# A change to a kernel

A Trainium2 kernel in Tile for eight cores. Each change is traced through the code before it is run; then its result is given, and at the end why.

## The inputs

From the reference program:

~~~python
kernel_name = 'mk_decoder_preln_d1_seqx_r8_8889a7'
~~~

The reference program's inputs, by name, type and shape, before any split over the cores:

~~~text
x: bfloat16 [8, 256, 256]
ctx_2048: bfloat16 [8, 1601, 256]
L0_attn_Wq: bfloat16 [256, 2048]
L0_attn_Wk: bfloat16 [256, 512]
L0_attn_Wv: bfloat16 [256, 512]
L0_attn_Wo: bfloat16 [2048, 256]
L0_xattn_q_w: bfloat16 [256, 256]
L0_xattn_q_b: bfloat16 [256]
L0_xattn_k_w: bfloat16 [256, 256]
L0_xattn_k_b: bfloat16 [256]
L0_xattn_v_w: bfloat16 [256, 256]
L0_xattn_v_b: bfloat16 [256]
L0_xattn_k_img_w: bfloat16 [256, 256]
L0_xattn_k_img_b: bfloat16 [256]
L0_xattn_v_img_w: bfloat16 [256, 256]
L0_xattn_v_img_b: bfloat16 [256]
L0_xattn_o_w: bfloat16 [256, 256]
L0_xattn_o_b: bfloat16 [256]
L0_xattn_norm_q_w: bfloat16 [256]
L0_xattn_norm_k_w: bfloat16 [256]
L0_xattn_norm_k_img_w: bfloat16 [256]
L0_ffn_Wr: bfloat16 [256, 8]
L0_ffn_Wg: bfloat16 [8, 256, 256]
L0_ffn_Wu: bfloat16 [8, 256, 256]
L0_ffn_Wd: bfloat16 [8, 256, 256]
~~~

## The kernel

This version passes the check below.

~~~python
from concourse import mybir
from concourse.masks import make_identity
F32 = mybir.dt.float32
BF16 = mybir.dt.bfloat16
I32 = mybir.dt.int32
ACTF = mybir.ActivationFunctionType
ALU = mybir.AluOpType
AX = mybir.AxisListType
CORES = ("core_a", "core_b", "hbm")
N_CTX = 1601
NT = 13
D = 256
def input_shard_spec():
    return {"x": (CORES, None, None), "ctx_2048": (CORES, None, None)}
def rows_of(t):
    return min(128, N_CTX - t * 128)
def interleave(main, fill, per):
    acc = 0.0
    for _ in main:
        acc += per
        while acc >= 1.0:
            acc -= 1.0
            next(fill, None)
    for _ in fill:
        pass
def kernel(tc, ins, outs):
    nc = tc.nc
    out = outs[0]
    V, S, T, G = nc.vector, nc.scalar, nc.tensor, nc.gpsimd
    with (
        tc.sbuf_pool(name="w", bufs=1) as wp,
        tc.sbuf_pool(name="t", bufs=2) as tp,
        tc.psum_pool(name="ps", bufs=1) as pp,
    ):
        def W(shape, dt, name):
            return wp.tile(shape, dt, name=name, tag=name)
        def TMP(shape, dt, tag, bufs=None):
            return tp.tile(shape, dt, name=tag, tag=tag, bufs=bufs)
        NB = {"mm": 3, "s": 2, "acc": 1}
        def PS(shape, dt=F32, tag="mm"):
            return pp.tile(shape, dt, name="ps_" + tag, tag=tag, bufs=NB[tag])
        with tc.block(schedule_with_timeline_sim=True):
            def wload(eng, name, shape, src):
                t = W(shape, BF16, name)
                eng.dma_start(out=t[:], in_=src)
                return t
            x_in = [wload(nc.sync, "x_in0", [128, D], ins["x"][0, 0:128])]
            x_in.append(wload(nc.sync, "x_in1", [128, D], ins["x"][0, 128:256]))
            wk = wload(nc.scalar, "wk", [128, 2, 512], ins["L0_attn_Wk"][:, :].rearrange("(c p) n -> p c n", p=128))
            wq = W([128, 2, 2048], BF16, "wq")
            wq_r = ins["L0_attn_Wq"][:, :].rearrange("(c p) n -> p c n", p=128)
            xw = {}
            def load_xw(eng, nm):
                xw[nm] = wload(eng, "xw_" + nm, [128, 2, D], ins[f"L0_xattn_{nm}_w"][:, :].rearrange("(c p) n -> p c n", p=128))
            nc.sync.dma_start(out=wq[:, :, 0:1024], in_=wq_r[:, :, 0:1024])
            nc.scalar.dma_start(out=wq[:, :, 1024:2048], in_=wq_r[:, :, 1024:2048])
            wv = wload(nc.sync, "wv", [128, 2, 512], ins["L0_attn_Wv"][:, :].rearrange("(c p) n -> p c n", p=128))
            load_xw(nc.scalar, "k_img")
            load_xw(nc.scalar, "q")
            wo = W([128, 16, D], BF16, "wo")
            wo_r = ins["L0_attn_Wo"][:, :].rearrange("(h p) n -> p h n", p=128)
            nc.sync.dma_start(out=wo[:, 0:8], in_=wo_r[:, 0:8])
            load_xw(nc.scalar, "k")
            ctx = W([128, NT, D], BF16, "ctx")
            ctx_img = ins["ctx_2048"][0, 0:256].rearrange("(t p) d -> p t d", p=128)
            ctx_txt = ins["ctx_2048"][0, 257:1537].rearrange("(t p) d -> p t d", p=128)
            nc.sync.dma_start(out=ctx[:, 0:2, :], in_=ctx_img)
            nc.sync.dma_start(out=wo[:, 8:16], in_=wo_r[:, 8:16])
            nc.sync.dma_start(out=ctx[0:64, 12, :], in_=ins["ctx_2048"][0, 1537:1601])
            nc.sync.dma_start(out=ctx[64:65, 12, :], in_=ins["ctx_2048"][0, 256:257])
            pcol_b, pcol = {}, {}
            for nm in ("k_img_b", "norm_k_img_w", "k_b", "norm_k_w", "norm_q_w"):
                pcol_b[nm] = wload(nc.sync, "pb_" + nm, [128, 2], ins["L0_xattn_" + nm][:].rearrange("(c p) -> p c", p=128))
            load_xw(nc.sync, "v_img")
            load_xw(nc.sync, "v")
            nc.sync.dma_start(out=ctx[:, 2:6, :], in_=ctx_txt[:, 0:4])
            nc.sync.dma_start(out=ctx[:, 6:12, :], in_=ctx_txt[:, 4:10])
            load_xw(nc.sync, "o")
            mw = {}
            for nm in ("Wg", "Wu", "Wd"):
                mw[nm] = wload(nc.sync, "mw_" + nm, [128, 8, 2, D], ins["L0_ffn_" + nm][:, :, :].rearrange("e (c p) f -> p e c f", p=128))
            ident = W([128, 128], BF16, "ident")
            make_identity(nc, ident[:])
            ones = W([128, 128], BF16, "ones")
            G.memset(ones[:], 1.0)
            mk0 = W([128, 2, 64], BF16, "mk0")
            G.memset(mk0[:], 0.0)
            G.affine_select(out=mk0[:, 0], in_=mk0[:, 0], pattern=[[1, 64]], base=0, channel_multiplier=-1, compare_op=ALU.is_ge, fill=-1e30)
            G.affine_select(out=mk0[:, 1], in_=mk0[:, 1], pattern=[[-1, 64]], base=-1, channel_multiplier=1, compare_op=ALU.is_ge, fill=-1e30)
            G.affine_select(out=mk0[:, 1], in_=mk0[:, 1], pattern=[[1, 64]], base=64, channel_multiplier=-1, compare_op=ALU.is_ge, fill=-1e30)
            mk1 = W([128, 64], BF16, "mk1")
            G.affine_select(out=mk1[:], in_=ones[:, 0:64], pattern=[[-1, 64]], base=-1, channel_multiplier=1, compare_op=ALU.is_ge, fill=0.0)
            G.affine_select(out=mk1[:], in_=mk1[:], pattern=[[1, 64]], base=64, channel_multiplier=-1, compare_op=ALU.is_ge, fill=0.0)
            vw = W([128, 3, 4, 129], BF16, "vw")
            G.memset(vw[:, :, :, 128:129], 1.0)
            brow = {}
            for nm in ("q", "o"):
                brow[nm] = W([128, D], BF16, "br_" + nm)
                G.memset(brow[nm][:], 0.0)
                G.dma_start(out=brow[nm][0:1, :], in_=ins[f"L0_xattn_{nm}_b"][:].unsqueeze(0))
            vcol = [wload(G, "vc_" + nm, [128, 2], ins[f"L0_xattn_{nm}_b"][:].rearrange("(c p) -> p c", p=128)) for nm in ("v_img", "v")]
            wr = wload(G, "wr", [128, 2, 8], ins["L0_ffn_Wr"][:, :].rearrange("(c p) e -> p c e", p=128))
            onesrow = W([128, 128], BF16, "onesrow")
            G.memset(onesrow[:], 0.0)
            for r in (0, 32, 64):
                G.memset(onesrow[r : r + 1, :], 1.0)
            pz = [W([128, 1152], BF16, f"pz{i}") for i in range(2)]
            for t in pz:
                G.memset(t[:].bitcast(F32), 0.0)
            for nm in pcol_b:
                pcol[nm] = W([128, 2], F32, "pf_" + nm)
                G.tensor_copy(out=pcol[nm][:], in_=pcol_b[nm][:])
            for nm in ("k_img", "k"):
                pcol[nm + "_bw"] = W([128, 2], F32, f"bw_{nm}")
                G.tensor_tensor(out=pcol[nm + "_bw"][:], in0=pcol[nm + "_b"][:], in1=pcol[f"norm_{nm}_w"][:], op=ALU.mult)
            wq4 = W([128, 2], F32, "wq4")
            G.tensor_scalar(out=wq4[:], in0=pcol["norm_q_w"][:], scalar1=0.25, scalar2=None, op0=ALU.mult)
            hm = W([128, 8, 128], BF16, "hm")
            G.memset(hm[:], 1.0)
            G.affine_select(out=hm[:], in_=hm[:], pattern=[[-16, 8], [0, 128]], base=0, channel_multiplier=1, compare_op=ALU.is_ge, fill=0.0)
            G.affine_select(out=hm[:], in_=hm[:], pattern=[[16, 8], [0, 128]], base=15, channel_multiplier=-1, compare_op=ALU.is_ge, fill=0.0)
            vbl = W([128, 2, 2, 128], BF16, "vbl")
            G.memset(vbl[:].bitcast(F32), 0.0)
            for i in range(2):
                for col in (32, 64):
                    G.tensor_copy(out=vbl[:, i, :, col : col + 1], in_=vcol[i][:].unsqueeze(2))
            vaug = W([128, NT, 16, 17], BF16, "vaug")
            G.memset(vaug[:, :, :, 16:17], 1.0)
            neghalf = W([128, 4], F32, "neghalf")
            G.memset(neghalf[:], -0.5)
            def rsqrt(v, n, tag):
                y = TMP([128, n], F32, tag + "_y")
                gate["pow"] = G.tensor_tensor(out=y[:], in0=v, in1=neghalf[:, 0:n], op=ALU.pow).ins
                return y
            def rsqrt_v(v256, tag):
                y = TMP([128, 1], F32, tag + "_y")
                z = TMP([128, 1], F32, tag + "_z")
                a = TMP([128, 1], F32, tag + "_a")
                V.tensor_scalar(out=y[:].bitcast(I32), in0=v256.bitcast(I32), scalar1=-0.5, scalar2=float(0x5F3759DF), op0=ALU.mult, op1=ALU.add)
                src = y
                for k, dst in ((3.0, z), (12.0, y)):
                    V.scalar_tensor_tensor(out=a[:], in0=src[:], scalar=v256, in1=src[:], op0=ALU.mult, op1=ALU.mult)
                    V.scalar_tensor_tensor(out=dst[:], in0=a[:], scalar=-k, in1=src[:], op0=ALU.add, op1=ALU.mult)
                    src = dst
                return y
            def ln_stats(src, mv, st_tag):
                st = TMP([128, 6], F32, st_tag)
                V.bn_stats(out=st[:], in_=src)
                V.bn_aggr(out=mv, in_=st[:])
            def ln_apply(src, mean, r, dst, tag, ptag="mm", eng="v"):
                xn = TMP([128, D], BF16, tag + "_xn")
                i = V.tensor_scalar(out=xn[:], in0=src, scalar1=mean, scalar2=r, op0=ALU.subtract, op1=ALU.mult)
                gate["xn"] = i.ins
                pt = PS([128, 2, 128], BF16, tag=ptag)
                for c in range(2):
                    T.transpose(out=pt[:, c, :], in_=xn[:, c * 128 : (c + 1) * 128], identity=ident[:])
                (S.copy if eng == "s" else V.tensor_copy)(out=dst, in_=pt[:])
            def layernorm_T(src, dst, tag, ptag="mm", eng="v"):
                mv = TMP([128, 2], F32, tag + "_mv")
                ln_stats(src, mv[:], tag + "_st")
                v = TMP([128, 1], F32, tag + "_v")
                if tag == "ln1":
                    V.tensor_scalar(out=v[:], in0=mv[:, 1:2], scalar1=1e-5, scalar2=256.0, op0=ALU.add, op1=ALU.mult)
                    r = rsqrt_v(v[:], tag)
                else:
                    V.tensor_scalar(out=v[:], in0=mv[:, 1:2], scalar1=1e-5, scalar2=None, op0=ALU.add)
                    r = rsqrt(v[:], 1, tag)
                ln_apply(src, mv[:, 0:1], r[:], dst, tag, ptag, eng)
            def warm(n, cols=512):
                p = PS([128, 512], tag="acc")
                dummy(p[:, 0:cols], n, wz[:, 0:cols])
            def dummy(dst, n, rhs):
                for i in range(n):
                    T.matmul(out=dst, lhsT=wz[:, 0:128], rhs=rhs, start=True, stop=True, skip_group_check=True)
            wz = W([128, 512], BF16, "wz")
            V.memset(wz[:], 0.0)
            warm(4)
            s0 = [PS([128, 2, 4, 128], tag="s") for _ in range(2)]
            for s_ in s0:
                for k2 in range(2):
                    T.matmul(out=s_[:, k2], lhsT=ident[:], rhs=mk0[:].rearrange("p b q -> p (b q)").unsqueeze(1).to_broadcast([128, 4, 128]), start=True, stop=False)
            zrec = W([128, 2, 48], F32, "zrec")
            x1 = W([128, 2, D], F32, "x1")
            xnT = W([128, 2, 256], BF16, "xnT")
            qT = W([128, 16, 256], BF16, "qT")
            kTw = W([128, 4, 256], BF16, "kTw")
            attnT = W([128, 2, 16, 128], BF16, "attnT")
            gate = {"dve": None}
            layernorm_T(x_in[0][:], xnT[:, :, 0:128], "ln1", "acc")
            with tc.issue_after(gate["xn"]):
                layernorm_T(x_in[1][:], xnT[:, :, 128:256], "ln1", "mm", "s")
            def win_attn1():
                def scores(kv):
                    s = PS([128, 2, 4, 64])
                    for b in range(2):
                        k0 = 64 * (1 + b)
                        T.matmul(out=s[:, b], lhsT=kTw[:, kv, k0 : k0 + 128], rhs=qT[:, 4 * kv : 4 * kv + 4, 64 * (2 + b) : 64 * (3 + b)], start=True, stop=True)
                    pr = pz[kv % 2]
                    live = pr[:].rearrange("p (b x) -> p b x", b=2)[:, :, 0:512].rearrange("p b (h q) -> p b h q", q=128)[:, :, :, 0:64]
                    S.activation(out=live, in_=s[:], func=ACTF.Exp, scale=1.0 / 128)
                    for b in range(2):
                        V.tensor_tensor(out=live[:, b], in0=live[:, b], in1=mk1[:].unsqueeze(1).to_broadcast([128, 4, 64]), op=ALU.mult)
                    return pr
                def values(kv, pr):
                    on = TMP([128, 4, 128], BF16, "won")
                    for hh in range(2):
                        o = PS([128, 2, 129])
                        for i in range(2):
                            h = 2 * hh + i
                            for b in range(2):
                                T.matmul(out=o[:, i, :], lhsT=pr[:, 512 * b + 128 * h : 512 * b + 128 * h + 128], rhs=vw[:, 1 + b, kv, :], start=b == 0, stop=b == 1)
                        rec = zrec[:, 1, 4 * kv + 2 * hh : 4 * kv + 2 * hh + 2].unsqueeze(2)
                        V.reciprocal(out=rec, in_=o[:, :, 128:129])
                        V.tensor_tensor(out=on[:, 2 * hh : 2 * hh + 2, :], in0=o[:, :, 0:128], in1=rec.to_broadcast([128, 2, 128]), op=ALU.mult)
                        yield
                    tr = PS([128, 4, 128], BF16)
                    for h in range(4):
                        T.transpose(out=tr[:, h, :], in_=on[:, h, :], identity=ident[:])
                    V.tensor_copy(out=attnT[:, 1, 4 * kv : 4 * kv + 4, :], in_=tr[:])
                    yield
                prs = [scores(0)]
                yield
                for kv in range(4):
                    if kv < 3:
                        prs.append(scores(kv + 1))
                        yield
                    yield from values(kv, prs[kv])
                y = PS([128, D])
                for h in range(16):
                    T.matmul(out=y[:], lhsT=attnT[:, 1, h, :], rhs=wo[:, h, :], start=h == 0, stop=h == 15)
                    if h % 4 == 3:
                        yield
                V.tensor_tensor(out=x1[:, 1, :], in0=y[:], in1=x_in[1][:], op=ALU.add)
                yield
            def win_attn0():
                p = PS([128, 4, 128], tag="acc")
                for kv in range(4):
                    for c in range(2):
                        T.matmul(out=p[:, kv, :], lhsT=wk[:, c, kv * 128 : (kv + 1) * 128], rhs=xnT[:, c, 0:128], start=c == 0, stop=c == 1)
                S.copy(out=kTw[:, :, 0:128], in_=p[:])
                for hb in range(4):
                    p = PS([128, 4, 128], tag="mm" if hb < 3 else "acc")
                    for j in range(4):
                        h = 4 * hb + j
                        for c in range(2):
                            T.matmul(out=p[:, j, :], lhsT=wq[:, c, h * 128 : (h + 1) * 128], rhs=xnT[:, c, 0:128], start=c == 0, stop=c == 1)
                    (S.copy if hb % 2 == 0 else V.tensor_copy)(out=qT[:, 4 * hb : 4 * hb + 4, 0:128], in_=p[:])
                prs = []
                for kk in range(2):
                    s = s0[kk]
                    for k2 in range(2):
                        kv = 2 * kk + k2
                        T.matmul(out=s[:, k2], lhsT=kTw[:, kv, 0:128], rhs=qT[:, 4 * kv : 4 * kv + 4, 0:128], start=False, stop=True)
                    pr = TMP([128, 2, 4, 128], BF16, "wp0")
                    S.activation(out=pr[:], in_=s[:], func=ACTF.Exp, scale=1.0 / 128)
                    prs.append(pr)
                    if kk == 0:
                        p = PS([128, 512], tag="acc")
                        for c in range(2):
                            T.matmul(out=p[:], lhsT=xnT[:, c, 0:128], rhs=wv[:, c, :], start=c == 0, stop=c == 1)
                        V.tensor_copy(out=vw[:, 0, :, 0:128], in_=p[:].rearrange("p (k d) -> p k d", k=4))
                transpose_w("k_img", "v")
                transpose_w("q")
                transpose_w("k")
                for kv in range(4):
                    pr = prs[kv // 2][:, kv % 2]
                    o = PS([128, 2, 512], tag="s")
                    ov = o[:, :, 0:258].rearrange("p a (i d) -> p a i d", d=129)
                    for h in range(4):
                        i = T.matmul(out=ov[:, h // 2, h % 2, :], lhsT=pr[:, h], rhs=vw[:, 0, kv, :], start=True, stop=True)
                    if kv == 3:
                        gate["pe"] = i.ins
                    rec = zrec[:, 0, 4 * kv : 4 * kv + 4].rearrange("p (a i) -> p a i", a=2).unsqueeze(3)
                    V.reciprocal(out=rec, in_=ov[:, :, :, 128:129])
                    on = TMP([128, 4, 128], BF16, "won0")
                    gate["dve"] = V.tensor_tensor(out=on[:].rearrange("p (a i) d -> p a i d", a=2), in0=ov[:, :, :, 0:128], in1=rec.to_broadcast([128, 2, 2, 128]), op=ALU.mult).ins
                    tr = PS([128, 4, 128], BF16)
                    for h in range(4):
                        T.transpose(out=tr[:, h, :], in_=on[:, h, :], identity=ident[:])
                    S.copy(out=attnT[:, 0, 4 * kv : 4 * kv + 4, :], in_=tr[:])
                y = PS([128, D], tag="acc")
                for h in range(16):
                    T.matmul(out=y[:], lhsT=attnT[:, 0, h, :], rhs=wo[:, h, :], start=h == 0, stop=h == 15)
                V.tensor_tensor(out=x1[:, 0, :], in0=y[:], in1=x_in[0][:], op=ALU.add)
            wT = {}
            ctxT = W([128, 2, NT * 128], BF16, "ctxT")
            kT = W([128, 2, NT * 128], BF16, "kT")
            ksq = W([128, 2, NT * 128], BF16, "ksq")
            rks = {}
            woP = W([128, 2, D], BF16, "woP")
            def transpose_w(nm, eng="s"):
                dst = W([128, 2, D], BF16, "wT_" + nm)
                pt = PS([128, 2, D], BF16)
                for c in range(2):
                    for o in range(2):
                        T.transpose(out=pt[:, c, o * 128 : (o + 1) * 128], in_=xw[nm][:, o, c * 128 : (c + 1) * 128], identity=ident[:])
                (S.copy if eng == "s" else V.tensor_copy)(out=dst[:], in_=pt[:])
                wT[nm] = dst
            def ctx_T(t0, n, eng="v"):
                pt = PS([128, 2, 512], BF16)
                w = min(n * 128, N_CTX - t0 * 128)
                for c in range(2):
                    for i in range(n):
                        r = rows_of(t0 + i)
                        T.transpose(out=pt[:, c, i * 128 : i * 128 + r], in_=ctx[:r, t0 + i, c * 128 : (c + 1) * 128], identity=ident[:r, :r])
                (S.copy if eng == "s" else V.tensor_copy)(out=ctxT[:, :, t0 * 128 : t0 * 128 + w], in_=pt[:, :, 0:w])
            def k_cols(a, b, nm, eng="v"):
                bias, wn = pcol[nm + "_b"], pcol[f"norm_{nm}_w"]
                for m in range(2):
                    p = PS([128, 512])
                    for c in range(2):
                        T.matmul(out=p[:, 0 : b - a], lhsT=wT[nm][:, c, m * 128 : (m + 1) * 128], rhs=ctxT[:, c, a:b], start=c == 0, stop=c == 1)
                    k, sq, ps = kT[:, m, a:b], ksq[:, m, a:b], p[:, 0 : b - a]
                    if eng == "v":
                        kb = TMP([128, 512], BF16, "kb")[:, 0 : b - a]
                        V.tensor_scalar(out=kb, in0=ps, scalar1=bias[:, m : m + 1], scalar2=None, op0=ALU.add)
                        V.tensor_tensor(out=sq, in0=kb, in1=kb, op=ALU.mult)
                        V.tensor_scalar(out=k, in0=kb, scalar1=wn[:, m : m + 1], scalar2=None, op0=ALU.mult)
                    else:
                        S.activation(out=k, in_=ps, func=ACTF.Identity, scale=wn[:, m : m + 1], bias=pcol[nm + "_bw"][:, m : m + 1])
                        S.activation(out=sq, in_=ps, func=ACTF.Square, bias=bias[:, m : m + 1])
            def k_norm(ts):
                n = len(ts)
                p = PS([128, NT])
                for i, t in enumerate(ts):
                    r = rows_of(t)
                    for m in range(2):
                        T.matmul(out=p[:r, i : i + 1], lhsT=ksq[:, m, t * 128 : t * 128 + r], rhs=ones[:, 0:1], start=m == 0, stop=m == 1)
                sq = W([128, n], F32, f"ssq{ts[0]}")
                f = n - (ts[-1] == NT - 1)
                if f < n:
                    V.memset(sq[:], 1.0)
                    V.tensor_scalar(out=sq[:65, f:n], in0=p[:65, f:n], scalar1=1.0 / 256, scalar2=1e-6, op0=ALU.mult, op1=ALU.add)
                V.tensor_scalar(out=sq[:, 0:f], in0=p[:, 0:f], scalar1=1.0 / 256, scalar2=1e-6, op0=ALU.mult, op1=ALU.add)
                r = rsqrt(sq[:], n, f"rk{ts[0]}")
                for i, t in enumerate(ts):
                    rks[t] = r[:, i : i + 1]
            def v_tile(t, eng="v"):
                p = PS([128, D])
                parts = [(0, rows_of(t), "v_img" if t < 2 else "v")] if t < NT - 1 else [(0, 64, "v"), (64, 65, "v_img")]
                for a, b, nm in parts:
                    for c in range(2):
                        T.matmul(out=p[a:b], lhsT=ctxT[:, c, t * 128 + a : t * 128 + b], rhs=wT[nm][:, c, :], start=c == 0, stop=c == 1)
                r = rows_of(t)
                (S.copy if eng == "s" else V.tensor_copy)(out=vaug[:r, t, :, 0:16], in_=p[:r].rearrange("p (h d) -> p h d", d=16))
            def ctx_first():
                ctx_T(0, 2)
                ctx_T(12, 1)
                yield
                k_cols(0, 256, "k_img", "s")
                yield
                k_cols(1536, 1600, "k", "s")
                k_cols(1600, 1601, "k_img", "s")
                yield
            def win1_proj():
                tok = slice(128, 256)
                p = PS([128, 2, 512], tag="s")
                pk = p[:, 0].rearrange("p (k t) -> p k t", k=4)
                for kv in range(4):
                    for c in range(2):
                        T.matmul(out=pk[:, kv, :], lhsT=wk[:, c, kv * 128 : (kv + 1) * 128], rhs=xnT[:, c, tok], start=c == 0, stop=c == 1)
                S.copy(out=kTw[:, :, tok], in_=pk)
                q = PS([128, 2, 512], tag="s")
                for vi, dst in ((1, p[:, 1]), (2, q[:, 0])):
                    for c in range(2):
                        T.matmul(out=dst, lhsT=xnT[:, c, 64 * vi : 64 * vi + 128], rhs=wv[:, c, :], start=c == 0, stop=c == 1)
                    S.copy(out=vw[:, vi, :, 0:128], in_=dst.rearrange("p (k d) -> p k d", k=4))
                yield
                p = PS([128, 2, 512], tag="s")
                for hb, dst in enumerate((q[:, 1], p[:, 0], p[:, 1], None)):
                    if hb == 3:
                        dst = PS([128, 2, 512], tag="s")[:, 0]
                    dst = dst.rearrange("p (j t) -> p j t", j=4)
                    for j in range(4):
                        h = 4 * hb + j
                        for c in range(2):
                            T.matmul(out=dst[:, j, :], lhsT=wq[:, c, h * 128 : (h + 1) * 128], rhs=xnT[:, c, tok], start=c == 0, stop=c == 1)
                    S.copy(out=qT[:, 4 * hb : 4 * hb + 4, tok], in_=dst)
                yield
            def ctx_second():
                transpose_w("v_img", "v")
                transpose_w("v", "v")
                yield
                for t in (0, 1):
                    v_tile(t)
                    yield
                v_tile(12)
                yield
                ctx_T(2, 4)
                yield
                k_cols(256, 768, "k")
                yield
                k_norm((2, 3, 4, 5))
                yield
            def ctx_rest():
                for t in (2, 3):
                    v_tile(t)
                    yield
                ctx_T(6, 4)
                yield
                k_cols(768, 1280, "k")
                yield
                k_norm((6, 7, 8, 9))
                yield
                for t in range(4, 8):
                    v_tile(t)
                    yield
                ctx_T(10, 2)
                yield
                k_cols(1280, 1536, "k")
                yield
                k_norm((10, 11))
                yield
                for t in range(8, 12):
                    v_tile(t)
                    yield
                pt = PS([128, 2, D], BF16)
                for c in range(2):
                    for o in range(2):
                        T.transpose(out=pt[:, c, o * 128 : (o + 1) * 128], in_=xw["o"][:, o, c * 128 : (c + 1) * 128], identity=ident[:])
                V.tensor_copy(out=woP[:], in_=pt[:])
                yield
                p = PS([128, D])
                for i in range(2):
                    for c in range(2):
                        T.matmul(out=p[:], lhsT=vbl[:, i, c, :], rhs=woP[:, c, :], start=i + c == 0, stop=i + c == 2)
                for r in (32, 64):
                    V.tensor_copy(out=brow["o"][r : r + 1, :], in_=p[r : r + 1])
                V.tensor_tensor(out=brow["o"][64:65, :], in0=p[64:65], in1=brow["o"][64:65, :], op=ALU.subtract)
                yield
            x2 = W([128, 2, D], F32, "x2")
            def feature_major(ob, nm):
                pt = PS([128, 2, 128], BF16)
                for c in range(2):
                    T.transpose(out=pt[:, c, :], in_=ob[:, 8 * c : 8 * c + 8, :].rearrange("p h d -> p (h d)"), identity=ident[:])
                oT = TMP([128, 2, 128], BF16, nm)
                V.tensor_copy(out=oT[:], in_=pt[:])
                return oT
            def o_proj(g, os):
                y = PS([128, D])
                T.matmul(out=y[:], lhsT=onesrow[:], rhs=brow["o"][:], start=True, stop=False)
                for i, o in enumerate(os):
                    for c in range(2):
                        T.matmul(out=y[:], lhsT=o[:, c, :], rhs=woP[:, c, :], start=False, stop=c == 1 and o is os[-1])
                V.tensor_tensor(out=x2[:, g, :], in0=y[:], in1=x1[:, g, :], op=ALU.add)
            def q_head(g, tag):
                xt = TMP([128, 2, 128], BF16, "xn2T")
                layernorm_T(x1[:, g, :], xt[:], "ln2", tag)
                p = PS([128, D], tag=tag)
                T.matmul(out=p[:], lhsT=onesrow[:], rhs=brow["q"][:], start=True, stop=False)
                for c in range(2):
                    T.matmul(out=p[:], lhsT=xt[:, c, :], rhs=wT["q"][:, c, :], start=False, stop=c == 1)
                if g == 0:
                    dummy(PS([128, 512], tag="s")[:, 0:256], 8, xt[:])
                sq = TMP([128, D], F32, "qsq")
                qs = TMP([128, 1], F32, "qss")
                S.activation(out=sq[:], in_=p[:], func=ACTF.Square, accum_out=qs[:])
                V.tensor_scalar(out=qs[:], in0=qs[:], scalar1=1.0 / 256, scalar2=1e-6, op0=ALU.mult, op1=ALU.add)
                rq = rsqrt(qs[:], 1, "rq")
                gate["rq"] = gate["pow"]
                qn = TMP([128, D], BF16, "qn")
                V.tensor_scalar(out=qn[:], in0=p[:], scalar1=rq[:], scalar2=None, op0=ALU.mult)
                pt = PS([128, 2, 128], BF16, tag=tag)
                for c in range(2):
                    T.transpose(out=pt[:, c, :], in_=qn[:, c * 128 : (c + 1) * 128], identity=ident[:])
                qs_ = TMP([128, 2, 128], BF16, "qs_")
                qp = TMP([128, 2, 8, 128], BF16, "qp")
                for c in range(2):
                    V.tensor_scalar(out=qs_[:, c, :], in0=pt[:, c, :], scalar1=wq4[:, c : c + 1], scalar2=None, op0=ALU.mult)
                    for a, b in ((0, 4), (4, 8)) if c == 0 else ((0, 8),):
                        V.tensor_tensor(out=qp[:, c, a:b], in0=hm[:, a:b], in1=qs_[:, c, :].unsqueeze(1).to_broadcast([128, b - a, 128]), op=ALU.mult)
                return qp
            def xattn(g):
                qp = q_head(g, "acc" if g == 0 else "mm")
                yield
                st = {}
                def finish(nm):
                    acc = st["acc"]
                    k = 16 if nm == "oiT" else 32
                    rec = zrec[:, g, k : k + 16].unsqueeze(2)
                    V.reciprocal(out=rec, in_=acc[:, :, 16:17])
                    ob = TMP([128, 16, 16], BF16, "ob")
                    V.tensor_tensor(out=ob[:], in0=acc[:, :, 0:16], in1=rec.to_broadcast([128, 16, 16]), op=ALU.mult)
                    return feature_major(ob, nm)
                def av(vt, lo, hi, pr, c, first, last):
                    if first and c == 0:
                        st["acc"] = PS([128, 16, 17], tag="acc")
                    for j in range(8):
                        h = 8 * c + j
                        T.matmul(
                            out=st["acc"][:, h, :],
                            lhsT=pr[lo:hi, j, :],
                            rhs=vaug[lo:hi, vt, h, :],
                            start=first and h == 0,
                            stop=last,
                            skip_group_check=True,
                        )
                def av_steps(t, half, prs):
                    if t == NT - 1:
                        av(t, 64, 65, prs[t, half], half, False, True)
                        if half == 1:
                            st["oi"] = finish("oiT")
                            for hf in range(2):
                                av(t, 0, 64, prs[t, hf], hf, True, False)
                    else:
                        av(t, 0, 128, prs[t, half], half, t == 0, t == NT - 2)
                units = [(t, half) for t in (0, 1, NT - 1, *range(2, NT - 1)) for half in range(2)]
                prs = {}
                for u, (t, c) in enumerate(units):
                    rows = rows_of(t)
                    s = PS([128, 8, 128], tag="s")
                    for b in range(2):
                        gate["score"] = T.matmul(out=s[:rows, 4 * b : 4 * b + 4, :], lhsT=kT[:, c, t * 128 : t * 128 + rows], rhs=qp[:, c, 4 * b : 4 * b + 4, :], start=True, stop=True).ins
                    pr = TMP([128, 8, 128], BF16, "pr", bufs=6)
                    prs[t, c] = pr
                    S.activation(out=pr[:rows], in_=s[:rows], func=ACTF.Exp, scale=rks[t][:rows])
                    if u >= 2:
                        av_steps(*units[u - 2], prs)
                    yield
                for u in (-2, -1):
                    av_steps(*units[u], prs)
                if g == 1:
                    p = PS([128, 512], tag="s")
                    dummy(p[:], 3, prs[units[-1]][:, 0:4, :])
                ot = finish("otT")
                o_proj(g, [st["oi"], ot])
                if g == 1:
                    S.activation(out=TMP([128, 1], F32, "pre")[:], in_=prs[units[-1]][:, 0, 0:1], func=ACTF.Silu)
                    dummy(p[:, 0:256], 20, ot[:])
                yield
            o_sb0 = W([128, D + 2], BF16, "o_sb0")
            G.memset(o_sb0[:, D : D + 2], 0.0)
            o_sb1 = W([128, D], BF16, "o_sb1")
            def moe(g):
                last = g == 1
                xt = TMP([128, 2, 128], BF16, "xn3T")
                layernorm_T(x2[:, g, :], xt[:], "ln3")
                yield
                p = PS([128, 8])
                for c in range(2):
                    T.matmul(out=p[:], lhsT=xt[:, c, :], rhs=wr[:, c, :], start=c == 0, stop=c == 1)
                lg = TMP([128, 8], F32, "lg")
                V.tensor_copy(out=lg[:], in_=p[:])
                m8 = TMP([128, 8], F32, "m8")
                V.max(out=m8[:], in_=lg[:])
                th = TMP([128, 2], F32, "rth")
                V.tensor_tensor(out=th[:, 0:1], in0=m8[:, 0:1], in1=m8[:, 1:2], op=ALU.subtract)
                S.activation(out=th[:, 0:1], in_=th[:, 0:1], func=ACTF.Tanh, scale=0.5)
                V.tensor_scalar(out=th[:, 1:2], in0=th[:, 0:1], scalar1=-0.5, scalar2=0.5, op0=ALU.mult, op1=ALU.add)
                wa = TMP([128, 8], F32, "wa")
                w8 = TMP([128, 8], F32, "w8")
                V.tensor_scalar(out=wa[:], in0=lg[:], scalar1=m8[:, 0:1], scalar2=th[:, 0:1], op0=ALU.is_ge, op1=ALU.mult)
                V.tensor_scalar(out=w8[:], in0=lg[:], scalar1=m8[:, 1:2], scalar2=th[:, 1:2], op0=ALU.is_ge, op1=ALU.mult)
                V.tensor_tensor(out=w8[:], in0=w8[:], in1=wa[:], op=ALU.add)
                if not last:
                    V.tensor_scalar(out=w8[:], in0=w8[:], scalar1=0.5, scalar2=None, op0=ALU.mult)
                yield
                acc = x2[:, g, :]
                if last:
                    def gate_up(e):
                        p = PS([128, 2, 2, 2, 128], tag="s")
                        for i in range(2):
                            for u, nm_ in enumerate(("Wg", "Wu")):
                                for f in range(2):
                                    for c in range(2):
                                        T.matmul(out=p[:, i, u, f, :], lhsT=mw[nm_][:, e + i, c, f * 128 : (f + 1) * 128], rhs=xt[:, c, :], start=c == 0, stop=c == 1)
                        return p
                    def hidden(p, single):
                        gs = TMP([128, 2, 2, 128], BF16, "gs2")
                        hh = TMP([128, 2, 2, 128], BF16, "hh2")
                        for sl in (slice(0, 1), slice(1, 2)) if single else (slice(0, 2),):
                            S.activation(out=gs[:, sl], in_=p[:, sl, 0], func=ACTF.Silu)
                            V.tensor_tensor(out=hh[:, sl], in0=p[:, sl, 1], in1=gs[:, sl], op=ALU.mult)
                        return hh
                    def down(e, hh):
                        y = PS([128, 2, D])
                        for i in range(2):
                            for f in range(2):
                                T.matmul(out=y[:, i], lhsT=hh[:, i, f, :], rhs=mw["Wd"][:, e + i, f, :], start=f == 0, stop=f == 1)
                        for i in range(2):
                            V.scalar_tensor_tensor(out=(o_sb1[:] if e + i == 7 else acc), in0=y[:, i], scalar=w8[:, e + i : e + i + 1], in1=acc, op0=ALU.mult, op1=ALU.add)
                    ps = [gate_up(0), gate_up(2)]
                    for e in (0, 2, 4, 6):
                        hh = hidden(ps[e // 2], e in (0, 6))
                        down(e, hh)
                        if e < 4:
                            ps.append(gate_up(e + 4))
                    yield
                    return
                for e in range(8):
                    p = PS([128, 2, 2, 128])
                    for u, nm_ in enumerate(("Wg", "Wu")):
                        for f in range(2):
                            for c in range(2):
                                T.matmul(out=p[:, u, f, :], lhsT=mw[nm_][:, e, c, f * 128 : (f + 1) * 128], rhs=xt[:, c, :], start=c == 0, stop=c == 1)
                    gs = TMP([128, 2, 128], BF16, "gs")
                    th = TMP([128, 2, 128], BF16, "th")
                    S.activation(out=th[:], in_=p[:, 0], func=ACTF.Tanh, scale=0.5)
                    V.scalar_tensor_tensor(out=gs[:], in0=th[:], scalar=1.0, in1=p[:, 0], op0=ALU.add, op1=ALU.mult)
                    hh = TMP([128, 2, 128], BF16, "hh")
                    V.tensor_tensor(out=hh[:], in0=p[:, 1], in1=gs[:], op=ALU.mult)
                    yield
                    y = PS([128, D])
                    for f in range(2):
                        T.matmul(out=y[:], lhsT=hh[:, f, :], rhs=mw["Wd"][:, e, f, :], start=f == 0, stop=f == 1)
                    V.scalar_tensor_tensor(out=(o_sb0[:, 0:D] if e == 7 else acc), in0=y[:], scalar=w8[:, e : e + 1], in1=acc, op0=ALU.mult, op1=ALU.add)
                    yield
            SAFE_LO, SAFE_HI = 1e-30, 1e20
            def unsafe(g):
                ok = TMP([128, 48], F32, "ok")
                V.tensor_scalar(out=ok[:], in0=zrec[:, g], scalar1=SAFE_LO, scalar2=None, op0=ALU.is_ge)
                V.scalar_tensor_tensor(out=ok[:], in0=zrec[:, g], scalar=SAFE_HI, in1=ok[:], op0=ALU.is_le, op1=ALU.mult)
                cnt = TMP([128, 1], F32, "okn")
                V.tensor_reduce(out=cnt[:], in_=ok[:], axis=AX.X, op=ALU.add)
                cb = TMP([128, 1], BF16, "okb")
                V.tensor_copy(out=cb[:], in_=cnt[:])
                p = PS([128, 1])
                T.matmul(out=p[0:1], lhsT=cb[:], rhs=ones[:, 0:1], start=True, stop=True)
                bad = o_sb0[0:1, D : D + 1] if g == 0 else W([1, 1], I32, "bad1")[:]
                if g == 0:
                    V.tensor_scalar(out=bad, in0=p[0:1], scalar1=128.0 * 48, scalar2=None, op0=ALU.is_lt)
                else:
                    V.scalar_tensor_tensor(out=bad, in0=p[0:1], scalar=128.0 * 48, in1=o_sb0[0:1, D : D + 1], op0=ALU.is_lt, op1=ALU.max)
                return bad
            def flag_of(bad, engines=mybir.ALL_ENGINES):
                return nc.values_load(bad, engines=engines, min_val=0, max_val=1, skip_runtime_bounds_check_because="a comparison result")
            def neg_max(s_, tag):
                m = TMP([128, 1], F32, tag)
                V.tensor_reduce(out=m[:], in_=s_, axis=AX.X, op=ALU.max)
                return m
            def slow_window(g):
                tok = slice(128 * g, 128 * g + 128)
                nk = 128 * (g + 1)
                for h in range(16):
                    kv = h // 4
                    p = PS([128, 256])
                    T.matmul(out=p[:, 0:nk], lhsT=qT[:, h, tok], rhs=kTw[:, kv, 0:nk], start=True, stop=True)
                    s_ = TMP([128, 256], F32, "sl_s")[:, 0:nk]
                    V.tensor_scalar(out=s_, in0=p[:, 0:nk], scalar1=1.0 / 128, scalar2=None, op0=ALU.mult)
                    G.affine_select(out=s_, in_=s_, pattern=[[-1, nk]], base=128 * g, channel_multiplier=1, compare_op=ALU.is_ge, fill=-3e38)
                    G.affine_select(out=s_, in_=s_, pattern=[[1, nk]], base=63 - 128 * g, channel_multiplier=-1, compare_op=ALU.is_ge, fill=-3e38)
                    m = neg_max(s_, "sl_m")
                    V.tensor_scalar(out=m[:], in0=m[:], scalar1=-1.0, scalar2=None, op0=ALU.mult)
                    pr = TMP([128, 256], BF16, "sl_p")
                    z = TMP([128, 1], F32, "sl_z")
                    S.activation(out=pr[:, 0:nk], in_=s_, func=ACTF.Exp, bias=m[:], accum_out=z[:])
                    V.reciprocal(out=z[:], in_=z[:])
                    pt = PS([128, 2, 128], BF16)
                    prT = TMP([128, 2, 128], BF16, "sl_pT")
                    for i in range(g + 1):
                        T.transpose(out=pt[:, i, :], in_=pr[:, 128 * i : 128 * i + 128], identity=ident[:])
                    V.tensor_copy(out=prT[:, 0 : g + 1], in_=pt[:, 0 : g + 1])
                    o = PS([128, 128])
                    for i in range(g + 1):
                        T.matmul(out=o[:], lhsT=prT[:, i, :], rhs=vw[:, 2 * i, kv, 0:128], start=i == 0, stop=i == g)
                    on = TMP([128, 128], BF16, "sl_on")
                    V.tensor_scalar(out=on[:], in0=o[:], scalar1=z[:], scalar2=None, op0=ALU.mult)
                    pt = PS([128, 128], BF16)
                    T.transpose(out=pt[:], in_=on[:], identity=ident[:])
                    V.tensor_copy(out=attnT[:, g, h, :], in_=pt[:])
                y = PS([128, D])
                for h in range(16):
                    T.matmul(out=y[:], lhsT=attnT[:, g, h, :], rhs=wo[:, h, :], start=h == 0, stop=h == 15)
                V.tensor_tensor(out=x1[:, g, :], in0=y[:], in1=x_in[g][:], op=ALU.add)
            def slow_cross(g):
                qp = q_head(g, "mm")
                rkb = ctxT[:].rearrange("p c k -> p (c k)").bitcast(F32)
                idf = TMP([128, 128], F32, "sl_id", bufs=1)
                V.tensor_copy(out=idf[:], in_=ident[:])
                onf = TMP([128, 128], F32, "sl_one", bufs=1)
                V.memset(onf[:], 1.0)
                for t in range(NT):
                    r = rows_of(t)
                    dg = TMP([128, 128], F32, "sl_dg")
                    V.tensor_scalar(out=dg[:r, 0:r], in0=idf[:r, 0:r], scalar1=rks[t][:r], scalar2=None, op0=ALU.mult)
                    p = PS([128, 128])
                    T.matmul(out=p[:, 0:r], lhsT=onf[:r, :], rhs=dg[:r, 0:r], start=True, stop=True)
                    V.tensor_copy(out=rkb[:, t * 128 : t * 128 + r], in_=p[:, 0:r])
                of = TMP([128, 16, 16], F32, "sl_o", bufs=1)
                for h in range(16):
                    c, j = h // 8, h % 8
                    s_ = ctx[:].rearrange("p t d -> p (t d)").bitcast(F32)
                    for a in range(0, N_CTX, 512):
                        b = min(a + 512, N_CTX)
                        p = PS([128, 512])
                        T.matmul(out=p[:, 0 : b - a], lhsT=qp[:, c, j, :], rhs=kT[:, c, a:b], start=True, stop=True)
                        V.tensor_tensor(out=s_[:, a:b], in0=p[:, 0 : b - a], in1=rkb[:, a:b], op=ALU.mult)
                    mi = neg_max(s_[:, 0:256], "sl_m")
                    V.tensor_tensor(out=mi[:], in0=mi[:], in1=s_[:, 1600:1601], op=ALU.max)
                    mt = neg_max(s_[:, 256:1600], "sl_mt")
                    for m in (mi, mt):
                        V.tensor_scalar(out=m[:], in0=m[:], scalar1=-1.0, scalar2=None, op0=ALU.mult)
                    pr = ksq[:, 0]
                    z = TMP([128, 3], F32, "sl_xz")
                    for k, (a, b, m) in enumerate(((0, 256, mi), (1600, 1601, mi), (256, 1600, mt))):
                        S.activation(out=pr[:, a:b], in_=s_[:, a:b], func=ACTF.Exp, bias=m[:], accum_out=z[:, k : k + 1])
                    V.tensor_tensor(out=z[:, 0:1], in0=z[:, 0:1], in1=z[:, 1:2], op=ALU.add)
                    V.reciprocal(out=z[:], in_=z[:])
                    prT = ksq[:, 1].rearrange("p (t q) -> p t q", q=128)
                    for t0 in range(0, NT, 4):
                        pt = PS([128, 4, 128], BF16)
                        n = min(4, NT - t0)
                        r = rows_of(t0 + n - 1)
                        for i in range(n):
                            ri = rows_of(t0 + i)
                            T.transpose(out=pt[:ri, i, :], in_=pr[:, (t0 + i) * 128 : (t0 + i) * 128 + ri], identity=ident[:])
                        V.tensor_copy(out=prT[:r, t0 : t0 + n, :], in_=pt[:r, 0:n, :])
                    L = NT - 1
                    o = PS([128, 16])
                    for k, (t, a, b) in enumerate(((0, 0, 128), (1, 0, 128), (L, 64, 65))):
                        T.matmul(out=o[:], lhsT=prT[a:b, t, :], rhs=vaug[a:b, t, h, 0:16], start=k == 0, stop=k == 2)
                    V.tensor_scalar(out=of[:, h, :], in0=o[:], scalar1=z[:, 0:1], scalar2=None, op0=ALU.mult)
                    o = PS([128, 16])
                    for t in range(2, NT):
                        b = 128 if t < L else 64
                        T.matmul(out=o[:], lhsT=prT[0:b, t, :], rhs=vaug[0:b, t, h, 0:16], start=t == 2, stop=t == L)
                    V.scalar_tensor_tensor(out=of[:, h, :], in0=o[:], scalar=z[:, 2:3], in1=of[:, h, :], op0=ALU.mult, op1=ALU.add)
                ob = TMP([128, 16, 16], BF16, "ob")
                V.tensor_copy(out=ob[:], in_=of[:])
                o_proj(g, [feature_major(ob, "otT")])
            every = [W([128, 8, D + 2 * (g == 0)], BF16, f"every{g}") for g in range(2)]
            any0 = W([1, 1], I32, "any0")
            def gather(g):
                ev, src = every[g], (o_sb0 if g == 0 else o_sb1)
                with tc.collective(replica_groups=[list(range(8))], shared_outs=[ev[:]], sems=1) as cc:
                    (recv,) = cc.sems
                    cc.remote_dma_broadcast_einops(ev[:], src[:], remote_sem=recv, repeat="R p f -> S p R f")
                    cc.wait_inc(recv, 16, acquire=[ev[:]])
                nc.sync.dma_start(out=out[:, g * 128 : (g + 1) * 128, :].rearrange("r p d -> p r d"), in_=ev[:, :, 0:D])
            win_attn0()
            with tc.issue_after(gate["pe"]), tc.issue_after(gate["dve"]):
                for _ in ctx_first():
                    pass
                k_norm((0, 1, 12))
            with tc.issue_after(gate["pe"]):
                for _ in win1_proj():
                    pass
            a0, a1 = xattn(0), xattn(1)
            next(a0)
            w1 = win_attn1()
            for _ in range(6):
                next(w1)
            second = ctx_second()
            next(second)
            next(a0)
            with tc.issue_after(gate["score"]):
                for _ in range(3):
                    next(second)
            def ctx_fill():
                for _ in second:
                    yield
                    if next(w1, 1) is None:
                        yield
                rest = ctx_rest()
                for _ in rest:
                    yield
                    for _ in range(3):
                        if next(w1, 1) is None:
                            yield
                next(a1)
            interleave(a0, ctx_fill(), 2.8)
            unsafe(0)
            for _ in range(8):
                next(a1)
            interleave(a1, moe(0), 1.0)
            bad1 = unsafe(1)
            gather(0)
            m1 = moe(1)
            next(m1)
            next(m1)
            V.tensor_reduce(out=any0[:], in_=every[0][0:1, :, D : D + 1].rearrange("p r o -> p (r o)"), axis=AX.X, op=ALU.max)
            for _ in m1:
                pass
        with tc.If(flag_of(bad1) != 0, preferred_fallthrough_block=False):
            for g in range(2):
                slow_window(g)
                slow_cross(g)
                for _ in moe(g):
                    pass
        gather(1)
        again = flag_of(any0[:], engines=[mybir.EngineType.Pool, mybir.EngineType.SP])
        for arm in tc.Switch({mybir.EngineType.Pool: again, mybir.EngineType.SP: again}, 2):
            if arm == 1:
                gather(0)
~~~

## The check

Each version is built for the chip and then run in the instruction-level simulator with its race detector on. The run must end, and the outputs must be finite and agree with the reference within bounds. A version can fail by a data race, a semaphore race, a deadlock, NaN or inf, wrong values, a read of memory that it has not written, or a refusal by the build. The simulator fills memory that was never written with NaN and refuses most reads of bytes that still belong to an earlier tile. Tile gives a tile its slot at its first write; tiles of one tag take their slots in the order in which the code first writes them, while other ready work may be reordered; a deadlock over slots is found when the kernel is built.

## Change 1, to the kernel above

~~~diff
--- before.py
+++ after.py
@@ -1,3 +1,4 @@
+from itertools import islice
 from concourse import mybir
 from concourse.masks import make_identity
 F32 = mybir.dt.float32
@@ -36,7 +37,7 @@
             return wp.tile(shape, dt, name=name, tag=name)
         def TMP(shape, dt, tag, bufs=None):
             return tp.tile(shape, dt, name=tag, tag=tag, bufs=bufs)
-        NB = {"mm": 3, "s": 2, "acc": 1}
+        NB = {"mm": 2, "s": 2, "acc": 1, "acc1": 1}
         def PS(shape, dt=F32, tag="mm"):
             return pp.tile(shape, dt, name="ps_" + tag, tag=tag, bufs=NB[tag])
         with tc.block(schedule_with_timeline_sim=True):
@@ -188,7 +189,7 @@
             gate = {"dve": None}
             layernorm_T(x_in[0][:], xnT[:, :, 0:128], "ln1", "acc")
             with tc.issue_after(gate["xn"]):
-                layernorm_T(x_in[1][:], xnT[:, :, 128:256], "ln1", "mm", "s")
+                layernorm_T(x_in[1][:], xnT[:, :, 128:256], "ln1", "acc1", "s")
             def win_attn1():
                 def scores(kv):
                     s = PS([128, 2, 4, 64])
@@ -239,7 +240,7 @@
                         T.matmul(out=p[:, kv, :], lhsT=wk[:, c, kv * 128 : (kv + 1) * 128], rhs=xnT[:, c, 0:128], start=c == 0, stop=c == 1)
                 S.copy(out=kTw[:, :, 0:128], in_=p[:])
                 for hb in range(4):
-                    p = PS([128, 4, 128], tag="mm" if hb < 3 else "acc")
+                    p = PS([128, 4, 128], tag=("mm", "mm", "acc1", "acc")[hb])
                     for j in range(4):
                         h = 4 * hb + j
                         for c in range(2):
@@ -393,7 +394,7 @@
                 k_norm((2, 3, 4, 5))
                 yield
             def ctx_rest():
-                for t in (2, 3):
+                for t in range(2, 6):
                     v_tile(t)
                     yield
                 ctx_T(6, 4)
@@ -402,7 +403,7 @@
                 yield
                 k_norm((6, 7, 8, 9))
                 yield
-                for t in range(4, 8):
+                for t in (6, 7):
                     v_tile(t)
                     yield
                 ctx_T(10, 2)
@@ -484,7 +485,7 @@
                     return feature_major(ob, nm)
                 def av(vt, lo, hi, pr, c, first, last):
                     if first and c == 0:
-                        st["acc"] = PS([128, 16, 17], tag="acc")
+                        st["acc"] = PS([128, 16, 17], tag="acc1" if g == 1 else "acc")
                     for j in range(8):
                         h = 8 * c + j
                         T.matmul(
@@ -495,23 +496,27 @@
                             stop=last,
                             skip_group_check=True,
                         )
+                L = NT - 1
+                order = (0, 1, L, *range(2, L)) if g == 0 else (*range(6, L), *range(2, 6), L, 0, 1)
+                parts = {"oiT": (64, 65), "otT": (0, 64)}
+                nms = ("oiT", "otT") if g == 0 else ("otT", "oiT")
                 def av_steps(t, half, prs):
-                    if t == NT - 1:
-                        av(t, 64, 65, prs[t, half], half, False, True)
+                    if t == L:
+                        av(t, *parts[nms[0]], prs[t, half], half, False, True)
                         if half == 1:
-                            st["oi"] = finish("oiT")
+                            st[nms[0]] = finish(nms[0])
                             for hf in range(2):
-                                av(t, 0, 64, prs[t, hf], hf, True, False)
+                                av(t, *parts[nms[1]], prs[t, hf], hf, True, False)
                     else:
-                        av(t, 0, 128, prs[t, half], half, t == 0, t == NT - 2)
-                units = [(t, half) for t in (0, 1, NT - 1, *range(2, NT - 1)) for half in range(2)]
+                        av(t, 0, 128, prs[t, half], half, t == order[0], t == order[-1])
+                units = [(t, half) for t in order for half in range(2)]
                 prs = {}
                 for u, (t, c) in enumerate(units):
                     rows = rows_of(t)
                     s = PS([128, 8, 128], tag="s")
                     for b in range(2):
                         gate["score"] = T.matmul(out=s[:rows, 4 * b : 4 * b + 4, :], lhsT=kT[:, c, t * 128 : t * 128 + rows], rhs=qp[:, c, 4 * b : 4 * b + 4, :], start=True, stop=True).ins
-                    pr = TMP([128, 8, 128], BF16, "pr", bufs=6)
+                    pr = TMP([128, 8, 128], BF16, "pr", bufs=8)
                     prs[t, c] = pr
                     S.activation(out=pr[:rows], in_=s[:rows], func=ACTF.Exp, scale=rks[t][:rows])
                     if u >= 2:
@@ -522,8 +527,8 @@
                 if g == 1:
                     p = PS([128, 512], tag="s")
                     dummy(p[:], 3, prs[units[-1]][:, 0:4, :])
-                ot = finish("otT")
-                o_proj(g, [st["oi"], ot])
+                ot = finish(nms[1])
+                o_proj(g, [st[nms[0]], ot])
                 if g == 1:
                     S.activation(out=TMP([128, 1], F32, "pre")[:], in_=prs[units[-1]][:, 0, 0:1], func=ACTF.Silu)
                     dummy(p[:, 0:256], 20, ot[:])
@@ -746,23 +751,26 @@
             with tc.issue_after(gate["score"]):
                 for _ in range(3):
                     next(second)
-            def ctx_fill():
-                for _ in second:
-                    yield
-                    if next(w1, 1) is None:
+            rest = ctx_rest()
+            def fill_a():
+                for fill in (second, islice(rest, 7)):
+                    for _ in fill:
                         yield
-                rest = ctx_rest()
-                for _ in rest:
-                    yield
-                    for _ in range(3):
-                        if next(w1, 1) is None:
-                            yield
+                        for _ in range(2):
+                            if next(w1, 1) is None:
+                                yield
+                for _ in w1:
+                    yield
                 next(a1)
-            interleave(a0, ctx_fill(), 2.8)
+            def both():
+                for _ in range(12):
+                    yield next(a0)
+                    yield next(a1)
+                yield from a0
+            interleave(islice(a0, 13), fill_a(), 2.0)
+            interleave(both(), rest, 0.6)
             unsafe(0)
-            for _ in range(8):
-                next(a1)
-            interleave(a1, moe(0), 1.0)
+            interleave(a1, moe(0), 1.3)
             bad1 = unsafe(1)
             gather(0)
             m1 = moe(1)
~~~

### Trace

1. Hunks in order.
- `islice` import.
- `NB`: "mm" 3 to 2 slots, new PSUM tag "acc1" with 1 slot.
- Second `ln1` transpose tile: "mm" to "acc1".
- `win_attn0` q tiles: tags mm, mm, acc1, acc.
- `ctx_rest`: `v_tile` 2..5 first, then 6, 7 after `k_norm((6, 7, 8, 9))`.
- `av`: g=1 accumulates in "acc1".
- `order`, `parts`, `nms`: g=1 runs t = 6..11, 2..5, 12, 0, 1, text first.
- "pr" `bufs` 6 to 8.
- Final `finish(nms[1])`, `o_proj`.
- New driver: `fill_a`, `both`, three `interleave` calls.

2. PSUM. "mm" at most 2 KiB (1 bank) x 2, "s" 4 KiB (2 banks) x 2, "acc" 1, "acc1" 1 ([128,4,128] fp32 = 2048 B). Total 2+4+1+1 = 8 banks, the same as the old 3+4+1. SBUF grows by two 2 KiB "pr" slots. No operand changes engine or memory.

3. Yield counts. `xattn`: 1 + 26 + 1 = 28. `win_attn1`: 1 + 4+4+4+3 + 4 + 1 = 21, 6 consumed, 15 left. `ctx_second`: 7, 4 consumed, 3 left (ctx_T, k_cols, k_norm 2..5). `ctx_rest`: 4+3+2+3+4+2 = 18; the first 7 are v2, v3, v4, v5, ctx_T(6), k_cols(768), k_norm(6..9). a0 has run q_head and u0.

4. First interleave: `islice(a0, 13)` runs u1..u13, two fill steps after each. Fill steps: 1 ctx_T(2), 2-3 w, 4 k_cols(256), 5-6 w, 7 k_norm(2..5), 8-9 w, 10 v2, 11-12 w, 13 v3, 14-15 w, 16 v4, 17-18 w, 19 v5, 20-21 w, 22 ctx_T(6), 23 w (15th), 24 k_cols(768) since w1 is spent, 25 k_norm(6..9), 26 `next(a1)` (q_head of g=1).
Before unit u, 2(u-1) steps have run. For g=0, tile t (2..11) is units 2t+2, 2t+3, with av two units later.
- u6 (t=2) needs kT and `rks[2]`: 10 steps done, step 7 covers it.
- av t=2 at u8: 14 done, v2 at 10. av t=3 at u10: 18, v3 at 13. av t=4 at u12: 22, v4 at 16. v5 at 19 precedes u14.
- av t=0 at u2, t=12 at u6, u7: v0, v1, v12 were written in the `issue_after(gate["score"])` block.
- q_head(1) reads `x1[:, 1]`, written at step 23.
Every read follows its write.

5. Second interleave. `both` alternates a0 u14.., a1 u0..: main step 2k+1 is a0 u(14+k), step 2k+2 is a1 u(k), k = 0..11; step 25 is a0's tail. Rest items: 1 v6, 2 v7, 3 ctx_T(10), 4 k_cols(1280), 5 k_norm(10,11), 6 v8, 7 v9, 8 v10, 9 v11, 10 woP, 11 brow. At 0.6 per step item n runs after step ceil(n/0.6): 2, 4, 5, 7, 9, 10, 12, 14, 15, 17, 19. Float rounding: after step 5 the sum is about 1.0; 0.6+0.6-1 = 0.19999999999999996, +0.6 = 0.7999999999999999, +0.6 rounds to about 1.4, -1 = 0.3999999999999999, +0.6 = 0.9999999999999999, so items 3, 6 and 9 can slip to steps 6, 11, 16.
Needs, both generators:
- av t=6: a0 u16 at step 5, a1 u2 at step 6; v6 after 2.
- av t=7: a0 u18 at step 9, a1 u4 at step 10; v7 after 4.
- av t=8: a0 u20 at step 13, a1 u6 at step 14; v8 after 11 at the latest.
- av t=9: steps 17, 18; v9 after 12.
- scores t=10: a0 u22 at step 17, a1 u8 at step 18; k_norm after 9.
- av t=10: steps 21, 22; v10 after 14.
- av t=11: a0 tail at step 25, a1 later; v11 after 16.
- `o_proj(0)` at step 25 reads woP and `brow["o"]`, done by 19.
If item 3 slips to 6, item 4 still follows at 7, so ctxT is written before k_cols.

6. `rks` slots. Tags `rk0_y`, `rk2_y`, `rk6_y`, `rk10_y` are distinct, one tile each, so a1's late reads of `rks[2..5]`, `rks[12]`, `rks[0]` see live tiles.

7. g=1 accumulation. `first = t == order[0]` = 6: new "acc1" tile at half 0, `start` only at h == 0. The Trainium skill, page "PSUM — Partial Sum Buffer", states that a start clears the written bits of the whole bank, so later heads overwrite at first touch on disjoint columns; heads 8..15 at half 1 do so. At t=12 `parts["otT"]` = rows 0:64 close the text sum, `finish("otT")` writes zrec 32:48. Then rows 64:65 with `first=True` open a new tile, and t=0, 1 add, last at t=1; `finish("oiT")` writes zrec 16:32. The image set is 0..255 plus row 256, as in g=0. `o_proj` adds both through the same woP, so order is immaterial. With acc in its own bank, a0's starts cannot clear a1's bits. The opening matmul with K=1 at row 64 followed by K=128 matmuls into the same bank: the page warns of different row tiles in one bank. The row-64 write is followed by full-array matmuls, which are of another tiling mode, so no two row tiles of one tiling mode meet. The 0:64 close and the 64:65 open go to different tiles, separated by the VectorE reads in `finish`.

8. "acc1" chain: ln1 pt, q tile hb=2, text acc, image acc. Each is read by code placed before the next tile's first write. "acc": warm, ..., q_head(0), g=0 accs, unchanged.

9. "mm" with 2 slots: does a third tile's first write precede, on some engine, a reader of the tile two back?
- `win_attn0`: hb0, hb1 copied at once; `transpose_w` x3 and `tr` each read directly after.
- `win_attn1` holds `y` across yields, fill steps 18 to 23: y written at w11 (step 17 is w10, 18 is w11). Between lie v5, ctx_T(6) and a0 units; each fill tile is written and read within its step, so one other slot suffices, serially.
- a0's `finish("oiT")` at u7 takes one tile, before y.
- q_head(1) "mm": ln pt (read), p, then pt; p's last reader `qn` precedes pt. y is released at step 23.
- `k_cols`: two tiles, each drained in turn.
- moe(0): `p` readers precede the yield; y is drained in its step.
- moe(1) `down`, slow paths: tiles drained in order.
No cycle forms.

10. "pr" with 8 slots: alternating allocation, av lags two units of its own stream, about 4 to 6 live; tile 12 half 0 is re-read one unit later. Within 8. g=1 tail: `prs[units[-1]]` is (1,1), 128 rows written. "qp" has 2 slots for two live tiles. "ob", "oiT", "otT" have 2 slots, one per g.

11. Third interleave: a1 has 14 units and a tail; moe(0) has 18 yields and reads x2[:,0], written at step 25. `unsafe(0)` follows both finishes of g=0; `zrec[:,1]` is full before `unsafe(1)`.

12. Weighing. All reads follow their writes, banks total 8, and no slot cycle was found. The riskiest spots are `y` held across steps with two "mm" slots, closed by each fill tile draining in its own step, and the a1 accumulator, closed by `tag="acc1" if g == 1`. A residual chance of a build-time deadlock from reordering remains. The version is expected to pass.

Verdict before the run: it passes the check (chance of passing: 80 in 100).

### Result

The version passed the check.

## Why change 1 passed

A near version read memory that it had not written, or went out of bounds:

~~~text
concourse.bass_interp.WorkerFailure: Worker process crashed during simulation: 1 (exit code 1), 2 (exit code 1), 3 (exit code 1), 4 (exit code 1), 5 (exit code 1), 6 (exit code 1), 7 (exit code 1), 8 (exit code 1)
Worker 1 raised RuntimeError: Attempt to read data for sbuf tensor vaug_222 (id: 50) accessed memory that's partially uninitialized
(The other workers' errors are in this exception's `raised`, and on stderr.)
~~~

From that version to this one:

~~~diff
--- before.py
+++ after.py
@@ -395,5 +395,5 @@
                 yield
             def ctx_rest():
-                for t in (2, 3):
+                for t in range(2, 6):
                     v_tile(t)
                     yield
@@ -404,5 +404,5 @@
                 k_norm((6, 7, 8, 9))
                 yield
-                for t in range(4, 8):
+                for t in (6, 7):
                     v_tile(t)
                     yield
~~~

The change lets `a1` run alongside `a0` in `both`, with `order = (*range(6, L), ...)` for g=1, and moves the filler. The tightest spot is each `vaug` tile: `v_tile(t)` must be traced before the `av` matmul that reads `vaug[lo:hi, vt, h, :]`. The rule, which the near version's failure bears out: Tile orders a read only after writes traced before it.

`fill_a` takes only `islice(rest, 7)`. With `for t in range(2, 6)` those seven items hold v2 to v5, so v4 lands at fill step 16, before the t=4 `av` at unit 12 (22 steps done), and v5 at step 19. The remaining v6 and v7 come after steps 2 and 4 of `both`, ahead of their reads at steps 5 and 9.

The near version kept `(2, 3)` and `range(4, 8)`. Its seven items are v2, v3, ctx_T(6), k_cols, k_norm, v4, v5. After the 15 `w1` yields are spent at step 23, v4 falls at step 24, after unit 12. That unit's `av` reads `vaug[0:128, 4, h, :]` for h = 0 to 7, where only column 16 was set by `G.memset(vaug[:, :, :, 16:17], 1.0)`. This matches "vaug_222 ... partially uninitialized". The message names no tile, but by the count t=4 is the only early read; v5 at step 25 still precedes unit 14.

The trace in hindsight. Step 4 decided it ("av t=4 at u12: 22, v4 at 16"), with step 5 covering v6 to v11.

Step 9 is false on `y`: "fill steps 18 to 23: y written at w11". `scores` and `values` use w1 yields 1 to 16, so `y` is first written at yield 17, the 11th of the 15 left, which is fill step 17, and read at yield 21, step 23; the label w11 holds, but the range is 17 to 23 (step 15 is w10, step 17 is w11). The tiles between are still v5 and ctx_T(6), so the argument stands. Step 10 is false on "ob": `finish` runs twice per g, so its four "ob" tiles share the two slots, each read at once by `feature_major`.

Step 5's slip of items 6 and 9 to steps 11 and 16 was estimated, not summed; both timings are safe. The pass settles the doubt about a build-time deadlock with two "mm" slots. The row-tile argument of step 7 stays not run on a chip.

To carry over. When generators are re-interleaved with `islice` counts or new ratios, number the fill steps and check that each tile's producer (here `v_tile(t)`) is traced before the unit that first reads it, including the lag of two units before `av`.
